# A change to a kernel

A Trainium2 kernel in raw Bass. Each change is traced through the code before it is run; then its result is given, and at the end why.

## The inputs

From the reference program:

~~~python
kernel_name = 'mk_seq_preln_d2_jaxref_r4_515e0a'
~~~

The reference program's inputs, by name, type and shape:

~~~text
L0_attn_x: float32 [4, 1024, 256]
L0_attn_W_in: float32 [256, 1024]
L0_attn_W_A: float32 [512, 16]
L0_attn_W_B: float32 [512, 16]
L0_attn_W_C: float32 [512, 16]
L0_attn_W_out: float32 [512, 256]
L0_attn_norm_w: float32 [512]
L0_ffn_gate_w: float32 [8, 256]
L0_ffn_gate_b: float32 [8]
L0_ffn_w1: float32 [8, 256, 512]
L0_ffn_b1: float32 [8, 512]
L0_ffn_w2: float32 [8, 512, 256]
L0_ffn_b2: float32 [8, 256]
L1_attn_W_qkv: float32 [768, 256]
L1_attn_W_o: float32 [256, 256]
L1_ffn_Wr: float32 [256, 16]
L1_ffn_Wg: float32 [16, 256, 128]
L1_ffn_Wu: float32 [16, 256, 128]
L1_ffn_Wd: float32 [16, 128, 256]
L1_ffn_Sg: float32 [256, 256]
L1_ffn_Su: float32 [256, 256]
L1_ffn_Sd: float32 [256, 256]
~~~

## The kernel

This version passes the check below. Parts that the changes do not touch are left out, as marked.

~~~python
import concourse.bass as bass
from concourse import mybir
from contextlib import ExitStack
FP32 = mybir.dt.float32
FP32R = mybir.dt.float32r
BF16 = mybir.dt.bfloat16
U32 = mybir.dt.uint32
ALU = mybir.AluOpType
ACT = mybir.ActivationFunctionType
AXX = mybir.AxisListType.X
P = 128
H = P // 2
BATCH, SEQ, DM = 4, 1024, 256
TOK = BATCH * SEQ
NT = TOK // P
TPB = SEQ // P
KD = DM // P
# ... lines 18 to 32 left out
    def wait(self):
        self.eng.wait_ge(self.sem, self.base + self.k)
# ... lines 35 to 42 left out
def wait(eng, sem, value):
    if not isinstance(value, int) or value > 0:
        eng.wait_ge(sem, value)
# ... lines 46 to 65 left out
def constants(nc, sb, early, sem):
    c = {}
    c["ident"] = ident = sb("ident", [P, P])
# ... lines 69 to 81 left out
    with nc.Block() as block:
        @block.gpsimd
        def _(pool):
            fills = ((ident, 0.0), (neg_tri, -1.0), (neg_suf, -1.0), (neg_one, -1.0), (one, 1.0),
# ... lines 86 to 89 left out
            nc.gpsimd.affine_select(out=ident[:], in_=ident[:], compare_op=ALU.not_equal, fill=1.0, base=0,
# ... lines 91 to 110 left out
G = 2
NG = NT // G
def front(nc, sb, pb, sem, c, x_in, w_in_dram, w_abc_dram, w_out_dram, norm_w_dram, x1_dram, w_gate_dram, gate_b_dram,
          gathered, kept, E, fetch):
    ident, mhalf, one, neg_one, causal4 = c["ident"], c["mhalf"], c["one"], c["neg_one"], c["causal4"]
# ... lines 116 to 126 left out
    w_gate = sb("w_gate", [P, KD, E])
# ... lines 128 to 133 left out
    xn = sb("xn", [P, B4, DM])
    xnt = sb("xnt", [P, 2, KD, P])
# ... lines 136 to 166 left out
    logits = sb("logits", [P, B4, E])
# ... lines 168 to 175 left out
    both = sb("both", [P, B4 + 1, E], BF16)
# ... lines 177 to 183 left out
    earlier = sb("earlier", [P, P], BF16)
# ... lines 185 to 197 left out
    ps_h = [pb(f"ps_h{h}", [P, DI]) for h in range(2)]
    ps_y = pb("ps_y", [P, KI, P])
    ps_o = pb("ps_o", [P, DM + 1])
    ps_ta = pb("ps_ta", [P, 4, P])
    ps_tb = pb("ps_tb", [P, 4, P])
    ps_s = pb("ps_s", [P, B4, P])
    ps_m = pb("ps_m", [P, DI])
    ps_cum = ps_m[:, 0:5 * S4 + 1]
    ps_abc = ps_m[:, 336:336 + 3 * NS]
    ps_logits = ps_m[:, 384:384 + B4 * E].rearrange("p (b e) -> p b e", e=E)
    ps_rank = ps_m[:, 416:416 + (B4 + 1) * E]
    ps_list = ps_s[:, 0:2, :]
# ... lines 210 to 223 left out
    (r_ln_steps, r_var_ready, r_rstd_ready, r_xn_ready, rt_done, r_xnt_ready, logits_done, logits_taken, sort_steps, soft_steps,
     shifted_ready, exp_ready, top_steps, both_ready, rank_done, row_ready, place_steps, pos_ready, kept_ready, list_steps,
     entry_ready, list_done, list_ready, padded) = (sem("p_" + n) for n in (
        "r_ln_steps", "r_var_ready", "r_rstd_ready", "r_xn_ready", "rt_done", "r_xnt_ready", "logits_done", "logits_taken",
# ... lines 228 to 238 left out
    def live(ch):
        return 0 <= ch < C
    with nc.Block() as block:
        @block.sync
        def _(sp):
# ... lines 244 to 255 left out
            sp.dma_start(w_gate[:], w_gate_dram.rearrange("(k p) n -> p k n", p=P)).then_inc(w_gate_loaded, 16)
# ... lines 257 to 266 left out
            for e0 in range(0, E, 4):
                rows = nc.values_load_multi_w_load_instructions(
                    pad_row[0:1, e0:e0 + 4], engines=[sp.engine], min_val=0, max_val=(E - 1) * CAP + TOK,
                    skip_runtime_bounds_check_because="a row is a region's start and a count of at most all tokens")[1]
# ... lines 271 to 276 left out
        def _(pool):
# ... lines 278 to 283 left out
            def gate(k, b):
                n = B4 * k + b
                pool.wait_ge(gated_ready, n + 1)
                pool.wait_ge(sig_ready, 2 * n + 2)
                nc.gpsimd.tensor_tensor(xi[:, k % 2, b, :], xi[:, k % 2, b, :], sig_z[:, n % 2, :],
                                        ALU.mult).then_inc(xi_ready, 1)
# ... lines 290 to 314 left out
            for k in range(C + 3):
                q, r, u = k - 1, k - 2, k - 3
                if live(k):
                    gate(k, 0)
                if live(r):
                    rsqrt_x1(r)
                if live(k):
                    gate(k, 1)
                    gate(k, 2)
# ... lines 324 to 329 left out
                if live(k):
                    gate(k, 3)
# ... lines 332 to 346 left out
        def _(dve):
# ... lines 348 to 363 left out
            def normalise_x(k, b):
# ... lines 365 to 367 left out
                nc.vector.tensor_scalar(xn[:, b, :], x_t[:, k % 3, b, :], mean_var[:, b, 0:1], rstd[:, b:b + 1],
                                        ALU.subtract, ALU.mult).then_inc(xn_ready, 1)
            def gate(k, b):
                n = B4 * k + b
                dve.wait_ge(sig_ready, 2 * n + 1)
                wait(dve, st_done, k - 1)
                nc.vector.tensor_tensor(xi[:, k % 2, b, :], ps_h[0][:], sig_a[:, n % 2, :], ALU.mult).then_inc(gated_ready, 1)
# ... lines 375 to 431 left out
            def sort(r):
                sort_chain.at(r)
                dve.wait_ge(logits_done, r + 1)
                nc.vector.tensor_tensor(logits[:], ps_logits, gate_b[:].unsqueeze(1).broadcast_to([P, B4, E]),
                                        ALU.add).then_inc(logits_taken, 1)
                dve.wait_ge(logits_taken, r + 1)
                for b in range(B4):
                    sort_chain.step(nc.vector.max(best[:, b, :], logits[:, b, :]))
# ... lines 440 to 443 left out
            def choose(r):
                top_chain.at(r)
                for b in range(B4):
                    top_chain.step(nc.vector.max_index(best_at[:, b, :], best[:, b, :], logits[:, b, :]))
# ... lines 448 to 485 left out
            for k in range(C + 3):
# ... lines 487 to 493 left out
                if live(k):
                    gate(k, 0)
                if live(u):
                    choose(u)
                if live(k):
                    gate(k, 1)
# ... lines 500 to 504 left out
                if live(k):
                    gate(k, 2)
# ... lines 507 to 520 left out
                if live(k):
                    gate(k, 3)
# ... lines 523 to 567 left out
            nc.vector.tensor_copy(tile_list[:], ps_list[0:1, :, 0:n_list]).then_inc(list_ready, 1)
# ... lines 569 to 571 left out
        def _(act):
            def copy_x(k, b):
# ... lines 574 to 576 left out
                nc.scalar.activation(xnt[:, n % 2], ps_ta[:, 0:KD, :], ACT.Copy).then_inc(xnt_ready, 1)
# ... lines 578 to 587 left out
            def copy_xi(k, b):
# ... lines 589 to 591 left out
                nc.scalar.activation(xit[:, n % 2], ps_ta[:], ACT.Copy).then_inc(xit_ready, 1)
            def copy_abc(k, b):
# ... lines 594 to 596 left out
                nc.scalar.activation(abc[:, k % 2, b, :], ps_abc, ACT.Copy).then_inc(abc_ready, 1)
# ... lines 598 to 614 left out
            def copy_bxt(q):
                act.wait_ge(bxt_done, q + 1)
                wait(act, s_done, q)
                nc.scalar.activation(bxt[:], ps_tb[:, 0, :], ACT.Copy).then_inc(bxt_ready, 1)
            def copy_c0(q):
                act.wait_ge(c0_done, q + 1)
                nc.scalar.activation(c0t[:], ps_tb[:], ACT.Copy).then_inc(c0_ready, 1)
            def copy_c1(q):
                act.wait_ge(c1_done, q + 1)
                nc.scalar.activation(c1t[:], ps_tb[:, :, H:P], ACT.Copy).then_inc(c1_ready, 1)
            def copy_cp(q):
                act.wait_ge(cp_done, q + 1)
                wait(act, y_done, B4 * q)
                nc.scalar.activation(cpt[:], ps_tb[:], ACT.Copy).then_inc(cp_ready, 1)
            def take(q, b):
# ... lines 630 to 632 left out
                nc.scalar.activation(ys[:, n % 2], ps_y[:], ACT.Copy).then_inc(ys_ready, 1)
# ... lines 634 to 636 left out
            def copy_x1(r, kd):
                act.wait_ge(rt_done, 2 * r + kd + 1)
                wait(act, logits_done, r)
                nc.scalar.activation(r_xnt[:, kd], ps_tb[:], ACT.Copy).then_inc(r_xnt_ready, 1)
# ... lines 641 to 704 left out
        def _(pe):
            def turn_x(k, b):
# ... lines 707 to 714 left out
                for j in range(KD):
                    last = nc.tensor.transpose(ps_ta[:, j, :], xn[:, b, j * P:(j + 1) * P], ident[:])
                last.then_inc(tx_done, 1)
            def go_in(k, b, h):
# ... lines 719 to 724 left out
                for j in range(KD):
                    last = nc.tensor.matmul(ps_h[h][:], xnt[:, n % 2, j, :], w_in[:, j, h * DI:(h + 1) * DI],
                                            start=(j == 0), stop=(j == KD - 1))
                last.then_inc(xz_done, 1)
            def turn_xi(k, b):
# ... lines 730 to 735 left out
                for j in range(KI):
                    last = nc.tensor.transpose(ps_ta[:, j, :], xi[:, k % 2, b, j * P:(j + 1) * P], ident[:])
# ... lines 738 to 750 left out
            def cumulate(q):
                pe.wait_ge(ea_ready, q + 1)
                wait(pe, logits_taken, q - 1)
# ... lines 754 to 757 left out
            def turn_bx(q):
# ... lines 759 to 763 left out
                nc.tensor.transpose(ps_tb[:, 0, :], bx[:].rearrange("p b n -> p (b n)"), ident[:]).then_inc(bxt_done, 1)
            def turn_c0(q):
                pe.wait_ge(bx_ready, 5 * q + 2)
                pe.wait_ge(bxt_ready, q + 1)
                for b in range(B4):
                    last = nc.tensor.transpose(ps_tb[:, b, :], masked(diag["c0"], b), ident[:])
                last.then_inc(c0_done, 1)
            def turn_c1(q):
                pe.wait_ge(bx_ready, 5 * q + 3)
                pe.wait_ge(c0_ready, q + 1)
                for b in range(B4):
                    last = nc.tensor.transpose(ps_tb[:, b, :], masked(diag["c1"], b), ident[:])
# ... lines 776 to 781 left out
            def turn_cp(q):
                pe.wait_ge(bx_ready, 5 * q + 4)
                for b in range(B4):
                    last = nc.tensor.transpose(ps_tb[:, b, :], masked(diag["p"], b), ident[:])
# ... lines 786 to 811 left out
            def turn_x1(r, kd):
# ... lines 813 to 818 left out
                for b in range(B4):
                    if kd == 0:
                        pe.wait_ge(r_xn_ready, B4 * r + b + 1)
                    last = nc.tensor.transpose(ps_tb[:, b, :], r_xn[:, r % 2, b, kd * P:(kd + 1) * P], ident[:])
                last.then_inc(rt_done, 1)
            def weigh(r, half):
                if half == 0:
# ... lines 826 to 830 left out
                    else:
                        pe.wait_ge(logits_taken, r)
# ... lines 833 to 836 left out
                for b in range(half * 2, half * 2 + 2):
                    for kd in range(KD):
                        last = nc.tensor.matmul(ps_logits[:, b, :], r_xnt[:, kd, b, :], w_gate[:, kd, :],
# ... lines 840 to 842 left out
            def rank(u):
                pe.wait_ge(both_ready, u + 1)
                if live(u + 3):
                    pe.wait_ge(abc_ready, B4 * (u + 3) + 2)
                elif u + 3 > C:
                    pe.wait_ge(logits_taken, u + 1)
                tiles = both[:].rearrange("p b e -> p (b e)")
                nc.tensor.matmul(ps_rank, earlier[:], tiles, start=True, stop=False)
                for j in range(1, B4 + 1):
                    last = nc.tensor.matmul(ps_rank[:, j * E:], all_ones[:], tiles[:, 0:(B4 + 1 - j) * E], start=False, stop=(j == B4))
                last.then_inc(rank_done, 1)
            pe.wait_ge(w_in_loaded, 16)
            turn_x(0, 0)
            for k in range(C + 3):
# ... lines 857 to 906 left out
                if live(u):
                    rank(u)
# ... lines 909 to 933 left out
            for i in range(2):
                last = nc.tensor.matmul(ps_list[0:1, i, :], entry[:, i:i + 1], ident[:], start=True, stop=True)
            last.then_inc(list_done, 1)
RING = 6
def run_experts(nc, sb, pb, sem, c, name, E, gathered, outputs, kept, up, down, weights, late, by_row=False):
    ident = c["ident"]
# ... lines 940 to 943 left out
    relu = b_up is not None
# ... lines 945 to 956 left out
    ps_x = pb(name + "ps_x", [P, KD, P])
    ps_h = [pb(f"{name}ps_h{s}", [P, width]) for s in range(2)]
    ps_ht = [pb(f"{name}ps_ht{s}", [P, blocks, P]) for s in range(2)]
    ps_y = [pb(f"{name}ps_y{s}", [P, DM]) for s in range(2)]
    x_loaded = [sem(f"{name}x_loaded{s}") for s in range(RING)]
    stored = [sem(f"{name}stored{s}") for s in range(RING)]
    xt_done, xt_ready, h_done, sig_ready, gated, h_ready, ht_done, ht_ready, y_done, y_ready = (sem(name + n) for n in (
        "xt_done", "xt_ready", "h_done", "sig_ready", "gated", "h_ready", "ht_done", "ht_ready", "y_done", "y_ready"))
    def entries(eng, t, what, top):
        n = min(4, n_list - t)
        return nc.values_load_multi_w_load_instructions(
            tiles[0:1, what, t:t + n], engines=[eng.engine], min_val=0, max_val=top,
            skip_runtime_bounds_check_because="every entry of the list is a minimum with this bound, or made from one")[1]
    def live(t):
        return 0 <= t < n_list
    with nc.Block() as block:
# ... lines 973 to 999 left out
        def _(pe):
# ... lines 1001 to 1003 left out
            def turn_x(t):
                pe.wait_ge(x_loaded[t % RING], 16 * (t // RING) + 16)
                wait(pe, xt_ready, t)
                for j in range(KD):
                    last = nc.tensor.transpose(ps_x[:, j, :], x_t[:, t % RING, j * P:(j + 1) * P], ident[:])
                last.then_inc(xt_done, 1)
            def go_up(t):
                pe.wait_ge(xt_ready, t + 1)
                wait(pe, h_ready, t - 1)
                for j in range(KD):
                    last = nc.tensor.matmul(ps_h[t % 2][:], xt[:, t % 2, j, :], w_up[:, j, bass.ts(expert[t], width)],
                                            start=(j == 0), stop=(j == KD - 1))
                last.then_inc(h_done, 1)
            def turn_h(t):
                pe.wait_ge(h_ready, t + 1)
                wait(pe, ht_ready, t - 1)
                for j in range(blocks):
                    last = nc.tensor.transpose(ps_ht[t % 2][:, j, :], h[:, t % 2, j * P:(j + 1) * P], ident[:])
# ... lines 1022 to 1031 left out
            for i in range(n_list + 3):
                if live(i):
                    turn_x(i)
                if live(i - 1):
                    go_up(i - 1)
# ... lines 1037 to 1043 left out
        def _(dve):
# ... lines 1045 to 1057 left out
            def finish(t):
                dve.wait_ge(y_done, t + 1)
                wait(dve, stored[t % RING], 16 * (t // RING))
                if b_down is not None:
# ... lines 1062 to 1079 left out
        def _(act):
            def copy_x(t):
                act.wait_ge(xt_done, t + 1)
                wait(act, h_done, t - 1)
                nc.scalar.activation(xt[:, t % 2], ps_x[:], ACT.Copy).then_inc(xt_ready, 1)
# ... lines 1085 to 1088 left out
            def copy_h(t):
                act.wait_ge(ht_done, t + 1)
                wait(act, y_done, t - 1)
                nc.scalar.activation(ht[:, t % 2], ps_ht[t % 2][:], ACT.Relu if relu else ACT.Copy).then_inc(ht_ready, 1)
# ... lines 1093 to 1107 left out
def project_qkv(nc, sb, pb, sem, c, x_dram, outputs, kept, sum_dram, w_qkv_dram, rope_dram, qkt_dram, v_dram, fetch):
    ident, mhalf = c["ident"], c["mhalf"]
    J = 4
    TG = J * P
# ... lines 1112 to 1129 left out
    xn = sb("d_xn", [P, J, DM])
    xnt = sb("d_xnt", [P, KD, TG])
# ... lines 1132 to 1136 left out
    ps_xnt = pb("d_ps_xnt", [P, KD, TG])
    ps_v = pb("d_ps_v", [P, J, DM])
    ps_qk = [pb(f"d_ps_qk{i}", [P, TG]) for i in range(NB)]
# ... lines 1140 to 1156 left out
    def live(g):
        return 0 <= g < groups
    with nc.Block() as block:
# ... lines 1160 to 1287 left out
        def _(act):
            act.wait_ge(w_loaded, 16)
            for n in range(NB):
                which, odd = n // 2, n % 2
                nc.scalar.activation(w_qk[:, :, n, :], w[:, :, which * DM + odd:(which + 1) * DM:2], ACT.Copy).then_inc(w_ready, 1)
            for n in range(NB):
                act.wait_ge(turn_done, n + 1)
                nc.scalar.activation(turn[:, n // 2, bass.ts(n % 2, TG)], ps_qk[n][:], ACT.Copy).then_inc(turn_ready, 1)
            def normalise(g):
                act.wait_ge(bias_ready, g + 1)
                wait(act, xnt_done, KD * g)
                for j in range(J):
                    nc.scalar.activation(xn[:, j, :], x2[:, g % 2, j, :], ACT.Identity, bias=bias[:, j:j + 1],
                                         scale=rstd[:, j:j + 1]).then_inc(xn_ready, 1)
            def copy_xn(g):
                for kd in range(KD):
                    act.wait_ge(xnt_done, KD * g + kd + 1)
                    wait(act, v_done, J * g)
                    nc.scalar.activation(xnt[:, kd, :], ps_xnt[:, kd, :], ACT.Copy).then_inc(xnt_ready, 1)
            def copy_v(g):
                for h in range(2):
# ... lines 1309 to 1311 left out
                    nc.scalar.activation(v_t[:, g % 2, 2 * h:2 * h + 2, :], ps_v[:, 2 * h:2 * h + 2, :], ACT.Copy).then_inc(v_ready, 1)
            def round_qk(g, n):
# ... lines 1314 to 1319 left out
                nc.scalar.activation(hi[:, g % 2, n, :], qk[:, n, :], ACT.Copy).then_inc(hi_ready, 1)
# ... lines 1321 to 1342 left out
        def _(pe):
            pe.wait_ge(spread_ready, 2)
            for n in range(NB):
                for i in range(J):
                    last = nc.tensor.transpose(ps_qk[n][:, bass.ts(i, P)], spread[:, n // 2, J * (n % 2) + i, :], ident[:])
                last.then_inc(turn_done, 1)
            def transpose_x(g):
                wait(pe, xnt_ready, KD * g)
                for kd in range(KD):
                    for j in range(J):
                        if kd == 0:
                            pe.wait_ge(xn_ready, J * g + j + 1)
                        last = nc.tensor.transpose(ps_xnt[:, kd, bass.ts(j, P)], xn[:, j, kd * P:(kd + 1) * P], ident[:])
                    last.then_inc(xnt_done, 1)
            def project_turned(g):
                for n in range(NB):
# ... lines 1359 to 1361 left out
                    for kd in range(KD):
                        if n == 0:
                            pe.wait_ge(xnt_ready, KD * g + kd + 1)
                        last = nc.tensor.matmul(ps_qk[n][:], w_qk[:, kd, n, :], xnt[:, kd, :], start=(kd == 0), stop=(kd == KD - 1))
                    last.then_inc(qk_done, 1)
            def project_v(g):
                for j in range(J):
                    wait(pe, v_ready, 2 * (g - 1) + j // 2 + 1)
                    for kd in range(KD):
                        last = nc.tensor.matmul(ps_v[:, j, :], xnt[:, kd, bass.ts(j, P)], w[:, kd, QK:3 * DM], start=(kd == 0), stop=(kd == KD - 1))
# ... lines 1372 to 1389 left out
def attention(nc, sb, pb, sem, c, q_first, k_first, first_loaded, qkt_dram, v_dram, heads_dram, inv_dram, fetch):
    ident = c["ident"]
# ... lines 1392 to 1411 left out
    ps_s = [pb(f"t_ps_s{i}", [P, STC]) for i in range(RS)]
    ps_st = [pb(f"t_ps_st{i}", [P, STC]) for i in range(RT)]
    ps_o = pb("t_ps_o", [P, 2 * QW])
# ... lines 1415 to 1477 left out
    def live(p):
        return 0 <= p < pairs
    with nc.Block() as block:
# ... lines 1481 to 1583 left out
        def _(act):
            def negate(p):
# ... lines 1586 to 1588 left out
                nc.scalar.activation(neg_max[:, p % 2, :], ps_max(p), ACT.Copy, scale=-1.0).then_inc(neg_ready, 1)
# ... lines 1590 to 1596 left out
            def take_out(p):
# ... lines 1598 to 1600 left out
                nc.scalar.activation(att[:, p % 2, :], ps_o[:], ACT.Copy).then_inc(att_ready, 1)
# ... lines 1602 to 1613 left out
        def _(pe):
            def bank_free(p, x):
                n = place_in_ring[p, x] - RS
                if n >= 0:
                    q, y = ring[n]
                    if y is None:
# ... lines 1620 to 1632 left out
            def transpose_max(p):
                bank_free(p, None)
                pe.wait_ge(piece_ready, NP * p + NP)
                nc.tensor.transpose(ps_max(p), row_max[:, p % 2, :], ident[:]).then_inc(maxt_done, 1)
# ... lines 1637 to 1662 left out
            def keep_busy(i, width):
                nc.tensor.matmul(ps_st[i % 2][:, 0:width], ident[:], c["causal4"][:, 0:width // P, :], start=True, stop=True)
# ... lines 1665 to 1689 left out
def back(nc, sb, pb, sem, c, E, heads_dram, inv_dram, res_dram, gathered, w_o_dram, w_gate_dram, total, xnt,
         shared, kept, fetch):
    ident, mhalf = c["ident"], c["mhalf"]
# ... lines 1693 to 1695 left out
    R, X = 3, 5
    w_o = sb("k_w_o", [P, KD, DM])
    w_gate = sb("k_w_gate", [P, KD, E])
    sums = sb("k_sums", [P, P])
    inv = sb("k_inv", [P, P])
    headst = sb("k_headst", [P, R, KD, G * P])
    inv_t = sb("k_inv_t", [P, R, KD, G * P])
    scaled = sb("k_scaled", [P, 2, KD, G * P])
    res = sb("k_res", [P, R, G, DM])
    stats = sb("k_stats", [P, G, 6])
    mean_var = sb("k_mean_var", [P, 2, G, 2])
    var_eps = sb("k_var_eps", [P, 2, G])
    rstd = sb("k_rstd", [P, 2, G])
    bias = sb("k_bias", [P, 2, G])
    xn = sb("k_xn", [P, X, G, 2, DM + 1])
    token = sb("k_token", [P, NT, 2])
    logits = sb("k_logits", [P, NT, E])
    best_at = sb("k_best_at", [P, G, 8], U32)
    hot = sb("k_hot", [P, G, 2, E])
    both = sb("k_both", [P, G + 1, E], BF16)
    free_row = sb("k_free_row", [P, E])
    row = sb("k_row", [P, G, E])
    hot_row = sb("k_hot_row", [P, G, 2, E])
    pos = sb("k_pos", [P, NT, 2], U32)
    experts = kept["experts"]
    zeros = sb("k_zeros", [P, DM + 1])
    earlier = sb("k_earlier", [P, P], BF16)
    all_ones = sb("k_all_ones", [P, P], BF16)
    region = sb("k_region", [P, E])
    count = sb("k_count", [P, E])
    count_i = sb("k_count_i", [P, E], U32)
    n_tiles = sb("k_n_tiles", [P, E])
    one_e = sb("k_one_e", [P, E])
    end = sb("k_end", [P, E])
    place_no = sb("k_place_no", [P, 1])
    room = sb("k_room", [P, E])
    passed = sb("k_passed", [P, 2, E])
    sums_of = sb("k_sums_of", [P, 2])
    entry = sb("k_entry", [P, 2])
    pad_row = sb("k_pad_row", [1, E], U32)
# ... lines 1736 to 1742 stand in the diff
    sh = sb("k_sh", [P, FB, G * P])
    ps_g = pb("k_ps_g", [P, FB, G * P])
    ps_u = pb("k_ps_u", [P, FB, G * P])
    g_done, u_done, sig_ready, gated, h_ready, y_done, y_added = (sem("n_" + n) for n in (
        "g_done", "u_done", "sig_ready", "gated", "h_ready", "y_done", "y_added"))
    ps_rank = ps_r[:, 0:(G + 1) * E]
    ps_list = ps_l[:, DM:2 * DM].rearrange("p (i n) -> p i n", n=P)
    (w_o_loaded, w_loaded, sums_loaded, inv_ready, inv_stored, set_up, scaled_ready, wo_done, x_ready, ln_steps, var_ready,
     rstd_ready, bias_ready, xn_ready, xt_done, xt_ready, logits_done,
     logits_taken, best_ready, top_steps, both_ready, rank_done, row_ready, place_steps, pos_ready, shifted_ready,
     exp_ready, list_steps, entry_ready, list_done, list_ready, padded) = (sem("n_" + n) for n in (
        "w_o_loaded", "w_loaded", "sums_loaded", "inv_ready", "inv_stored", "set_up", "scaled_ready", "wo_done", "x_ready",
        "ln_steps", "var_ready", "rstd_ready", "bias_ready", "xn_ready", "xt_done", "xt_ready", "logits_done", "logits_taken", "best_ready", "top_steps", "both_ready", "rank_done",
        "row_ready", "place_steps", "pos_ready", "shifted_ready", "exp_ready", "list_steps", "entry_ready", "list_done",
        "list_ready", "padded"))
    x_loaded = [sem(f"n_x_loaded{s}") for s in range(R)]
    scattered = [sem(f"n_scattered{s}") for s in range(X)]
    places_written, spare_written = sem("n_places_written"), sem("n_spare_written")
    def live(g):
        return 0 <= g < NG
    def going_up(tick):
# ... lines 1764 to 1769 stand in the diff
            def load(g):
                s, batch, w = g % R, g // 4, g % 4
                if g == NG - 4:
                    sp.wait_ge(inv_stored, 16)
                wait(sp, x_ready, g - R + 1)
                pairs = slice(batch * PAIRS, (batch + 1) * PAIRS)
                for kd, part in ((0, 3 - w), (1, w)):
                    cols = slice(kd * QW, (kd + 1) * QW)
                    sp.dma_start(headst[:, s, kd, :], heads_dram[pairs, part * 32:part * 32 + HD, cols]).then_inc(x_loaded[s], 16)
                    sp.dma_start(inv_t[:, s, kd, :], inv_dram[pairs, part:part + 1, cols]
                                 .broadcast_to([PAIRS, HD, QW])).then_inc(x_loaded[s], 16)
                sp.dma_start(res[:, s], res_dram[g * G * P:(g + 1) * G * P, :].rearrange("(j p) n -> p j n", p=P)).then_inc(x_loaded[s], 16)
            load(0)
            load(1)
            load(2)
            sp.dma_start(sums[:], sums_of_batch(heads_dram, BATCH - 1)).then_inc(sums_loaded, 16)
            for g in range(3, NG):
                if g == 7:
                    sp.wait_ge(inv_ready, 1)
                    sp.dma_start(inverse_of_batch(inv_dram, BATCH - 1), inv[:]).then_inc(inv_stored, 16)
                load(g)
            sp.wait_ge(set_up, 11)
            sp.wait_ge(spare_written, 1)
            for e in range(E):
                sp.dma_start(gathered[E * CAP + e * P:E * CAP + (e + 1) * P, :], zeros[:]).then_inc(padded, 16)
            sp.wait_ge(list_ready, 1)
            for e0 in range(0, E, 4):
                rows = nc.values_load_multi_w_load_instructions(
                    pad_row[0:1, e0:e0 + 4], engines=[sp.engine], min_val=0, max_val=(E - 1) * CAP + TOK,
                    skip_runtime_bounds_check_because="a row is a region's start and a count of at most all tokens")[1]
                for at in rows:
                    sp.dma_start(gathered[bass.ds(at, P), :], zeros[:]).then_inc(padded, 16)
            sp.wait_ge(padded, 32 * E)
        @block.gpsimd
        def _(pool):
# ... lines 1805 to 1821 left out
            def scatter(g, j):
# ... lines 1823 to 1825 left out
                for i in range(2):
                    nc.gpsimd.indirect_dma_start(
                        out=gathered[:, :], out_offset=bass.IndirectOffsetOnAxis(ap=pos[:, g * G + j, i:i + 1], axis=0),
                        in_=xn[:, g % X, j, i, :], in_offset=None).then_inc(scattered[g % X], 16)
# ... lines 1830 to 1835 left out
                    scatter(tick - 3, 1)
            for s in range(X):
                pool.wait_ge(scattered[s], 32 * G * len(range(s, NG, X)))
        @block.vector
        def _(dve):
            norm_chain = Chain(dve, ln_steps, 2 * G)
            top_chain = Chain(dve, top_steps, 2 * G + 2)
            place_chain = Chain(dve, place_steps, 2)
            def invert():
                dve.wait_ge(sums_loaded, 16)
                nc.vector.reciprocal(inv[:], sums[:]).then_inc(inv_ready, 1)
            def scale(g):
                dve.wait_ge(x_loaded[g % R], 80 * (g // R) + 80)
                wait(dve, wo_done, g - 1)
                nc.vector.tensor_tensor(scaled[:, g % 2], headst[:, g % R], inv_t[:, g % R], ALU.mult).then_inc(scaled_ready, 1)
            def add_res(g):
                dve.wait_ge(wo_done, g + 1)
                nc.vector.tensor_tensor(total[:, g * G:(g + 1) * G], res[:, g % R], ps_wo[g % 2][:], ALU.add).then_inc(x_ready, 1)
            def measure(g):
                dve.wait_ge(x_ready, g + 1)
                norm_chain.at(g)
                for j in range(G):
                    norm_chain.step(nc.vector.bn_stats(stats[:, j, :], total[:, g * G + j, :]))
                norm_chain.wait()
                for j in range(G):
                    norm_chain.step(nc.vector.bn_aggr(mean_var[:, g % 2, j, :], stats[:, j, :]))
                norm_chain.wait()
                nc.vector.tensor_scalar(var_eps[:, g % 2], mean_var[:, g % 2, :, 1], LN_EPS, None, ALU.add).then_inc(var_ready, 1)
            def centre(g):
                dve.wait_ge(rstd_ready, g + 1)
                wait(dve, xn_ready, G * (g - 1))
                nc.vector.scalar_tensor_tensor(out=bias[:, g % 2], in0=mean_var[:, g % 2, :, 0], scalar=-1.0, in1=rstd[:, g % 2],
                                               op0=ALU.mult, op1=ALU.mult).then_inc(bias_ready, 1)
            def choose(g):
# ... lines 1870 to 1876 stand in the diff
                    top_chain.step(nc.vector.max(best[:, t, :], logits[:, t, :]))
                top_chain.wait()
                for j, t in enumerate(tiles):
                    top_chain.step(nc.vector.max_index(best_at[:, j, :], best[:, t, :], logits[:, t, :]))
                top_chain.wait()
                top_chain.link(nc.vector.tensor_copy(best_all[:, these, :], best_at[:, :, 0:2]))
                top_chain.link(nc.vector.tensor_tensor(hot[:].rearrange("p j i e -> p (j i) e"),
                                                       experts[:].unsqueeze(1).broadcast_to([P, 2 * G, E]),
                                                       best_all[:, these, :].rearrange("p j i -> p (j i)").unsqueeze(2).broadcast_to([P, 2 * G, E]),
                                                       ALU.is_equal))
                wait(dve, rank_done, g)
                nc.vector.tensor_tensor(both[:, 0:G], hot[:, :, 0, :], hot[:, :, 1, :], ALU.add).then_inc(both_ready, 1)
            def gate(k):
                dve.wait_ge(sig_ready, k + 1)
                nc.vector.tensor_tensor(sh[:], ps_g[:], sh[:], ALU.mult).then_inc(gated, 1)
                dve.wait_ge(gated, k + 1)
                dve.wait_ge(u_done, k + 1)
                nc.vector.tensor_tensor(sh[:], ps_u[:], sh[:], ALU.mult).then_inc(h_ready, 1)
            def add_shared(k):
                dve.wait_ge(y_done, k + 1)
                dve.wait_ge(xn_ready, G * (k + 1))
                these = total[:, k * G:(k + 1) * G]
                nc.vector.tensor_tensor(these, these, ps_g[:],
                                        ALU.add).then_inc(y_added, 1)
            def place(g):
                place_chain.at(g)
                dve.wait_ge(rank_done, g + 1)
                wait(dve, row_ready, 2 * g)
                nc.vector.tensor_tensor(row[:], free_row[:].unsqueeze(1).broadcast_to([P, G, E]),
                                        ps_rank[:, 0:G * E].rearrange("p (j e) -> p j e", e=E), ALU.add).then_inc(row_ready, 1)
                dve.wait_ge(row_ready, 2 * g + 1)
                nc.vector.tensor_tensor(free_row[:], free_row[:], ps_rank[:, G * E:(G + 1) * E], ALU.add).then_inc(row_ready, 1)
                place_chain.link(nc.vector.tensor_tensor(hot_row[:], hot[:], row[:].unsqueeze(2).broadcast_to([P, G, 2, E]), ALU.mult))
                place_chain.link(nc.vector.reduce_sum(pos_f_all[:, g * G:(g + 1) * G, :], hot_row[:], AXX))
                nc.vector.tensor_copy(pos[:, g * G:(g + 1) * G, :], pos_f_all[:, g * G:(g + 1) * G, :]).then_inc(pos_ready, 1)
            scale(0)
            scale(1)
            dve.wait_ge(set_up, 11)
            for tick in range(NG + 2):
# ... lines 1916 to 1921 stand in the diff
                    centre(tick)
                if live(tick + 2):
                    scale(tick + 2)
                if tick == 2:
                    invert()
                if tick == NG + 1:
                    nc.vector.tensor_tensor(soft[:], logits[:], best[:, :, 0:1].broadcast_to([P, NT, E]), ALU.subtract).then_inc(shifted_ready, 1)
# ... lines 1929 to 1938 stand in the diff
            nc.vector.tensor_copy(pad_row[:], free_row[0:1, :]).then_inc(list_ready, 1)
            chain.link(nc.vector.tensor_tensor(count[:], free_row[:], region[:], ALU.subtract))
            chain.link(nc.vector.tensor_scalar(count_i[:], count[:], float(P - 1), None, ALU.add))
            chain.link(nc.vector.tensor_scalar(count_i[:], count_i[:], P.bit_length() - 1, None, ALU.logical_shift_right))
            chain.link(nc.vector.tensor_copy(n_tiles[:], count_i[:]))
            chain.step(nc.vector.tensor_scalar(room[:], n_tiles[:], -float(P), float(CAP), ALU.mult, ALU.add))
            chain.link(nc.vector.tensor_tensor_scan(end[:], one_e[:], n_tiles[:], 0.0, ALU.mult, ALU.add))
            chain.link(nc.vector.tensor_scalar(passed[:, 0], end[:], place_no[:], None, ALU.is_le))
            chain.link(nc.vector.tensor_tensor(passed[:, 1], passed[:, 0], room[:], ALU.mult))
            chain.link(nc.vector.reduce_sum(sums_of[:], passed[:], AXX))
            nc.vector.tensor_scalar(entry[:, 0:1], sums_of[:, 0:1], float(E - 1), None, ALU.min).then_inc(entry_ready, 1)
            nc.vector.scalar_tensor_tensor(out=entry[:, 1:2], in0=place_no[:], scalar=float(P), in1=sums_of[:, 1:2], op0=ALU.mult,
                                           op1=ALU.add).then_inc(entry_ready, 1)
            dve.wait_ge(list_done, 1)
            nc.vector.tensor_copy(tile_list[:], ps_list[0:1, :, 0:n_list]).then_inc(list_ready, 1)
            dve.wait_ge(list_ready, 2)
        @block.scalar
        def _(act):
            for kd in range(KD):
                act.dma_start(w_o[:, kd, :], w_o_dram.rearrange("(u e) n -> u e n", e=2 * HD)[:, kd * HD:(kd + 1) * HD, :]).then_inc(w_o_loaded, 16)
            act.dma_start(w_gate[:], w_gate_dram.rearrange("(k p) n -> p k n", p=P)).then_inc(w_loaded, 16)
            def normalise(g):
                act.wait_ge(bias_ready, g + 1)
                if g >= X:
                    act.wait_ge(scattered[g % X], 32 * G * (g // X))
                for j in range(G):
                    nc.scalar.activation(xn[:, g % X, j, :, 0:DM], total[:, g * G + j, :].unsqueeze(1).broadcast_to([P, 2, DM]), ACT.Identity,
                                         bias=bias[:, g % 2, j:j + 1], scale=rstd[:, g % 2, j:j + 1]).then_inc(xn_ready, 1)
                if g == 0:
                    act.wait_ge(set_up, 11)
                nc.scalar.activation(xn[:, g % X, :, :, DM], token[:, g * G:(g + 1) * G, :], ACT.Copy).then_inc(places_written, 1)
            def copy_x(g):
                act.wait_ge(xt_done, g + 1)
                nc.scalar.activation(xnt[:, :, g * G * P:(g + 1) * G * P], ps_xnt[g % 2][:], ACT.Copy).then_inc(xt_ready, 1)
            def sigmoid(k):
                act.wait_ge(g_done, k + 1)
                wait(act, y_done, k)
                nc.scalar.activation(sh[:], ps_g[:], ACT.Sigmoid).then_inc(sig_ready, 1)
            for g in range(NG):
                if g == 2:
                    fetch(act)
                normalise(g)
                copy_x(g)
                if going_up(g + 1) is not None:
                    sigmoid(going_up(g + 1))
            act.wait_ge(shifted_ready, 2)
            nc.scalar.activation(soft[:], soft[:], ACT.Exp).then_inc(exp_ready, 1)
            nc.scalar.activation(soft_best[:], soft_best[:], ACT.Exp).then_inc(exp_ready, 1)
            act.wait_ge(exp_ready, 2)
        @block.tensor
        def _(pe):
            def attend(g):
                pe.wait_ge(scaled_ready, g + 1)
                wait(pe, x_ready, g - 1)
                for j in range(G):
                    for kd in range(KD):
                        last = nc.tensor.matmul(ps_wo[g % 2][:, j, :], scaled[:, g % 2, kd, j * P:(j + 1) * P], w_o[:, kd, :],
                                                start=(kd == 0), stop=(kd == KD - 1))
                last.then_inc(wo_done, 1)
            def turn_x(g):
                wait(pe, xt_ready, g - 1)
                for j in range(G):
                    pe.wait_ge(xn_ready, G * g + j + 1)
                    for kd in range(KD):
                        last = nc.tensor.transpose(ps_xnt[g % 2][:, kd, j * P:(j + 1) * P], xn[:, g % X, j, 0, kd * P:(kd + 1) * P], ident[:])
# ... lines 2004 to 2013 stand in the diff
                pe.wait_ge(both_ready, g + 1)
                tiles = both[:].rearrange("p j e -> p (j e)")
                nc.tensor.matmul(ps_rank, earlier[:], tiles, start=True, stop=False)
                for j in range(1, G + 1):
                    last = nc.tensor.matmul(ps_rank[:, j * E:], all_ones[:], tiles[:, 0:(G + 1 - j) * E], start=False, stop=(j == G))
                last.then_inc(rank_done, 1)
            def go_up(k):
                cols = slice(k * G * P, (k + 1) * G * P)
                if k == 0:
                    pe.wait_ge(shared_loaded, 48)
                wait(pe, y_added, k)
                for f in range(FB):
                    for kd in range(KD):
                        last = nc.tensor.matmul(ps_g[:, f, :], w_up[:, kd, f * P:(f + 1) * P], xnt[:, kd, cols], start=(kd == 0), stop=(kd == KD - 1))
                last.then_inc(g_done, 1)
                for f in range(FB):
                    for kd in range(KD):
                        last = nc.tensor.matmul(ps_u[:, f, :], w_up[:, kd, FS + f * P:FS + (f + 1) * P], xnt[:, kd, cols],
                                                start=(kd == 0), stop=(kd == KD - 1))
                last.then_inc(u_done, 1)
            def go_down(k):
                pe.wait_ge(h_ready, k + 1)
                for j in range(G):
                    for f in range(FB):
                        last = nc.tensor.matmul(ps_g[:, j, :], sh[:, f, j * P:(j + 1) * P], w_down[:, f, :], start=(f == 0), stop=(f == FB - 1))
                last.then_inc(y_done, 1)
            pe.wait_ge(w_o_loaded, 32)
            attend(0)
            for tick in range(NG + 2):
                if live(tick + 1):
# ... lines 2044 to 2059 stand in the diff
            last.then_inc(list_done, 1)
def finish(nc, sb, pb, sem, c, outputs, kept, total, xnt, weights, out_dram):
    w_up, w_down, w_loaded = weights
    FB = FS // P
    R = 4
    ye = sb("f_ye", [P, R, 2, G, DM])
    y = sb("f_y", [P, 2, G, DM])
    sig = sb("f_sig", [P, 2, FB, G * P])
    act_g = sb("f_act_g", [P, 2, FB, G * P])
    ht = sb("f_ht", [P, 2, FB, G * P])
    ps_g = [pb(f"f_ps_g{s}", [P, FB, G * P]) for s in range(2)]
    ps_u = [pb(f"f_ps_u{s}", [P, FB, G * P]) for s in range(2)]
    ps_y = [pb(f"f_ps_y{s}", [P, G, DM]) for s in range(2)]
    g_done, u_done, y_done, sig_ready, gated, h_ready, one_added, two_added, summed = (sem("f_" + n) for n in (
        "g_done", "u_done", "y_done", "sig_ready", "gated", "h_ready", "one_added", "two_added", "summed"))
    loaded = [sem(f"f_loaded{s}") for s in range(R)]
    stored = [sem(f"f_stored{s}") for s in range(2)]
    NS = NG - SHARED_BACK
    order = []
    for k in range(NS + 1):
        order += [k] if k < SHARED_BACK else []
        order += [SHARED_BACK + k - 1] if k else []
    turn = {g: q for q, g in enumerate(order)}
    def live(k):
        return 0 <= k < NS
    with nc.Block() as block:
        @block.vector
        def _(dve):
            def gate(k):
                dve.wait_ge(sig_ready, k + 1)
                nc.vector.tensor_tensor(act_g[:, k % 2], ps_g[k % 2][:], sig[:, k % 2], ALU.mult).then_inc(gated, 1)
                dve.wait_ge(gated, k + 1)
                dve.wait_ge(u_done, k + 1)
                wait(dve, y_done, k - 1)
                nc.vector.tensor_tensor(ht[:, k % 2], ps_u[k % 2][:], act_g[:, k % 2], ALU.mult).then_inc(h_ready, 1)
# ... lines 2095 to 2113 left out
            for k in range(NS + 1):
                if live(k):
                    gate(k)
# ... lines 2117 to 2148 left out
        def _(pe):
            def go_up(k):
                cols = slice((SHARED_BACK + k) * G * P, (SHARED_BACK + k + 1) * G * P)
                for f in range(FB):
                    for kd in range(KD):
                        last = nc.tensor.matmul(ps_g[k % 2][:, f, :], w_up[:, kd, f * P:(f + 1) * P],
                                                xnt[:, kd, cols], start=(kd == 0), stop=(kd == KD - 1))
                last.then_inc(g_done, 1)
                wait(pe, h_ready, k - 1)
                for f in range(FB):
                    for kd in range(KD):
                        last = nc.tensor.matmul(ps_u[k % 2][:, f, :], w_up[:, kd, FS + f * P:FS + (f + 1) * P],
                                                xnt[:, kd, cols], start=(kd == 0), stop=(kd == KD - 1))
                last.then_inc(u_done, 1)
# ... lines 2163 to 2171 left out
            for k in range(NS + 1):
                if live(k):
                    wait(pe, gated, k - 1)
                    go_up(k)
                if live(k - 1):
                    go_down(k - 1)
def build(nc, x, w_in, w_abc, w_out, norm_w, gate_w, gate_b, w1, b1, w2, b2, w_qkv, w_o, rope, w_route, w_gu, w_d,
# ... lines 2179 to 2196 left out
        return {"E": E, "pos": sb("pos_all", [P, NT, 2], U32), "prob": sb("prob_all", [P, NT, 2]),
                "tiles": sb("tile_list", [1, 2, 2 * NT + E - 1], U32), "best_at": sb("best_all", [P, NT, 2]),
                "pos_f": sb("pos_f_all", [P, NT, 2]), "moved": sb("moved", [P, E]), "shift": sb("shift", [P, NT, 2]),
                "experts": sb("experts", [P, E])}
# ... lines 2201 to 2206 left out
    with ExitStack() as whole:
        keep = lambda n, s, d=FP32: whole.enter_context(nc.sbuf_tensor(n, s, d))
        sem = lambda n: whole.enter_context(nc.semaphore(n))
# ... lines 2210 to 2240 left out
        kept.update(best=wsb("r1_best", [P, NT, 8]), soft=wsb("r1_soft", [P, NT, E1]), soft_best=wsb("r1_soft_best", [P, NT, 2]),
                    sum=wsb("r1_soft_sum", [P, NT]), inv=wsb("r1_soft_inv", [P, NT]), steps=Chain(nc.vector, sem("r1_settled"), 3))
# ... lines 2243 to 2251 left out
    steps, E = kept["steps"], kept["E"]
# ... lines 2253 to 2336 left out
~~~

## The check

Each version is built for the chip and then run in the instruction-level simulator with its race detector on. The run must end, and the outputs must be finite and agree with the reference within bounds. A version can fail by a data race, a semaphore race, a deadlock, NaN or inf, wrong values, a read of memory that it has not written, or a refusal by the build. The simulator fills memory that was never written with NaN and refuses most reads of bytes that still belong to an earlier tile.

## Change 1, to the kernel above

~~~diff
--- before.py
+++ after.py
@@ -1736,7 +1736,7 @@
     ps_wo = [pb(f"k_ps_wo{s}", [P, G, DM]) for s in range(2)]
     ps_xnt = [pb(f"k_ps_xnt{s}", [P, KD, G * P]) for s in range(2)]
     ps_l = pb("k_ps_l", [P, 2 * DM])
-    ps_logits = ps_l[:, 0:G * E].rearrange("p (j e) -> p j e", e=E)
+    ps_logits = [ps_l[:, s * G * E:(s + 1) * G * E].rearrange("p (j e) -> p j e", e=E) for s in range(2)]
     ps_r = pb("k_ps_r", [P, 2 * DM])
     w_up, w_down, shared_loaded = shared
     FB = FS // P
@@ -1764,6 +1764,8 @@
         return (tick - FIRST_SHARED) // 2 if tick >= FIRST_SHARED and (tick - FIRST_SHARED) % 2 == 0 and tick < FIRST_SHARED + 2 * SHARED_BACK else None
     def coming_down(tick):
         return going_up(tick - 1)
+    def adding(tick):
+        return going_up(tick - 2)
     with nc.Block() as block:
         @block.sync
         def _(sp):
@@ -1870,7 +1872,7 @@
                 tiles = range(g * G, (g + 1) * G)
                 these = slice(g * G, (g + 1) * G)
                 dve.wait_ge(logits_done, g + 1)
-                nc.vector.tensor_copy(logits[:, these, :], ps_logits).then_inc(logits_taken, 1)
+                nc.vector.tensor_copy(logits[:, these, :], ps_logits[g % 2]).then_inc(logits_taken, 1)
                 top_chain.at(g)
                 dve.wait_ge(logits_taken, g + 1)
                 for t in tiles:
@@ -1916,6 +1918,10 @@
                 if live(tick):
                     add_res(tick)
                     measure(tick)
+                if coming_down(tick) is not None:
+                    gate(coming_down(tick))
+                if adding(tick) is not None:
+                    add_shared(adding(tick))
                 if live(tick - 2):
                     choose(tick - 2)
                 if live(tick):
@@ -1929,10 +1935,6 @@
                     nc.vector.tensor_tensor(soft_best[:], best[:, :, 0:2], best[:, :, 0:1].broadcast_to([P, NT, 2]), ALU.subtract).then_inc(shifted_ready, 1)
                 if live(tick - 2):
                     place(tick - 2)
-                if going_up(tick) is not None:
-                    gate(going_up(tick))
-                if coming_down(tick) is not None:
-                    add_shared(coming_down(tick))
             chain = Chain(dve, list_steps, 9)
             chain.at(0)
             dve.wait_ge(row_ready, 2 * NG)
@@ -2004,10 +2006,10 @@
                 last.then_inc(xt_done, 1)
             def weigh(g):
                 pe.wait_ge(xt_ready, g + 1)
-                wait(pe, logits_taken, g)
+                wait(pe, logits_taken, g - 1)
                 for j in range(G):
                     for kd in range(KD):
-                        last = nc.tensor.matmul(ps_logits[:, j, :], xnt[:, kd, (g * G + j) * P:(g * G + j + 1) * P], w_gate[:, kd, :],
+                        last = nc.tensor.matmul(ps_logits[g % 2][:, j, :], xnt[:, kd, (g * G + j) * P:(g * G + j + 1) * P], w_gate[:, kd, :],
                                                 start=(kd == 0), stop=(kd == KD - 1))
                 last.then_inc(logits_done, 1)
             def rank(g):
@@ -2044,16 +2046,16 @@
                     attend(tick + 1)
                 if live(tick - 1):
                     turn_x(tick - 1)
-                if live(tick - 2):
-                    rank(tick - 2)
+                if going_up(tick) is not None:
+                    go_up(going_up(tick))
                 if live(tick - 1):
                     if tick == 1:
                         pe.wait_ge(w_loaded, 16)
                     weigh(tick - 1)
-                if going_up(tick) is not None:
-                    go_up(going_up(tick))
                 if coming_down(tick) is not None:
                     go_down(coming_down(tick))
+                if live(tick - 2):
+                    rank(tick - 2)
             pe.wait_ge(entry_ready, 2)
             for i in range(2):
                 last = nc.tensor.matmul(ps_list[0:1, i, :], entry[:, i:i + 1], ident[:], start=True, stop=True)
~~~

### Trace

1. The diff, hunk by hunk.
- `ps_logits` becomes two views of `ps_l`, columns `s*G*E` to `(s+1)*G*E`.
- `adding(tick)` is new and means `going_up(tick - 2)`.
- `choose` copies from `ps_logits[g % 2]`.
- DVE `gate` and `add_shared` move ahead of `choose`; gate(k) runs one tick later, and so does add_shared(k).
- The old DVE calls at the end of the tick are removed.
- PE `weigh` waits for `logits_taken` g - 1 instead of g, and writes `ps_logits[g % 2]`.
- PE `go_up` moves before `weigh`, and `rank` moves to the end of the tick.

2. Space and banks. `ps_l = pb("k_ps_l", [P, 2 * DM])` is 512 fp32 per partition, 2048 bytes, exactly one bank. `ps_wo` (2), `ps_xnt` (2), `ps_l` and `ps_r` are one bank each, and no PSUM tensor is added. Both logits slots lie from column 0 up to 4E, and `ps_list` starts at column 256. Both slots are therefore in the same bank on the same 128 partitions; only the columns differ.

3. Do the `start` flags of one slot spoil the other? Each (g, j) accumulation finishes its `kd` loop before the next starts on the same engine. The Trainium skill's PSUM page says that a first matmul clears the written bits of the bank but leaves its data. A finished slot keeps its values, so accumulation is sound.

4. Are the bytes of a slot protected? weigh(2) reuses slot 0 and waits for `logits_taken` 1, the increment of choose(0)'s copy. weigh(3) waits for 2, and weigh(15) for 14, the copy of choose(13), which read slot 1. Per byte, the reuse is closed by `wait(pe, logits_taken, g - 1)`.

5. Is the bank protected? In the old code weigh(g) waited for `logits_taken` g, so choose(g-1) had finished reading `ps_l`. Now take g = 1 at PE tick 2. Its waits are `pe.wait_ge(xt_ready, 2)` and `wait(pe, logits_taken, 0)`, and the latter emits nothing because of `value > 0`. On DVE at tick 2, choose(0) waits for `logits_done` 1, which weigh(0) gave at PE tick 1, and then reads slot 0 from `ps_l`. PE writes slot 1 of that bank at the same stage.

6. Does another chain order the two? Before weigh(1), PE tick 2 runs attend(3), which needs `scaled_ready` 4 and `x_ready` 2. scale(3) is issued at DVE tick 1, and `x_ready` 2 comes from add_res(1), also DVE tick 1. turn_x(1) needs normalise(1), which rests on centre(1) of DVE tick 1. copy_x(1) follows turn_x(1). None of these waits for choose(0), which is at DVE tick 2. A go_up there, if any, waits only on `shared_loaded` or on `y_added`, and `add_shared` precedes `choose` in the tick.

7. The reverse direction: does choose(0) finish before weigh(1), or wait for it? Its wait is `logits_done` 1, satisfied by weigh(0) alone. The DVE work ahead of it is add_res(2) and measure(2), needing attend(2) of PE tick 1, plus any shared work. None of these needs weigh(1). rank(0), which needs choose(0)'s `both_ready`, now stands after weigh(1). In the old order rank(tick-2) preceded weigh(tick-1) and would also have ordered choose(tick-2) before it; that closure is gone too.

8. A middle trip, PE tick 8: weigh(7) waits for `logits_taken` 6, from choose(5). choose(6) at DVE tick 8 reads slot 0, while weigh(7) writes slot 1. rank(5), last in PE tick 7, needs choose(5) only. The last pair is weigh(15) against choose(14) at tick 16, the same. Every trip from g = 1 to 15 has a TensorE write and a VectorE read of one bank and the same quadrants with no order. The PSUM page says disjoint columns of one bank do not help: these two engines must be kept apart by bank and quadrant.

9. Deadlock on the moved work? Let T be the tick of go_up(k).
- go_up(k) needs add_shared(k-1) at DVE tick T, which needs go_down(k-1) of PE tick T-1.
- sigmoid(k) follows copy_x(T-1), which needs turn_x(T-1), ahead of go_up(k) on PE.
- gate(k) at DVE T+1 needs `sig_ready` and `u_done`, both reached from PE tick T.
- go_down(k) at PE T+1 needs gate(k), which comes before choose(T-1).
- rank(T-1) comes last at PE T+1 and needs choose(T-1); place(T-1) follows it on DVE.

No cycle appears.

10. Shared buffers. sigmoid(k) waits for `y_done` k before overwriting `sh`. go_up(k+1) waits for `y_added` k+1 before overwriting `ps_g` and `ps_u`. add_shared(k) still waits for `xn_ready` G(k+1) before altering `total`. These hold.

11. Does go_up read `xnt` early? It formerly stood behind weigh(T-1), so groups up to T-1 were ready. Now weigh(T-2) covers groups up to T-2. With T = FIRST_SHARED + 2k this suffices when FIRST_SHARED is at least 2. That constant is in left-out lines, as is SHARED_BACK, which decides whether the last `adding` falls within tick 17. Neither supports a verdict.

12. Weighing: the only fault that rests wholly on printed lines is the unordered sharing of the `ps_l` bank, first met at tick 2 by weigh(1) and choose(0), and repeated on every later group. Bytes, flags and waits otherwise hold. The forecast is a data race in the form of a PSUM bank conflict; a pass would need the checker to judge only bytes.

Verdict before the run: it fails with a data race (chance of passing: 23 in 100).

### Result

The version failed with a data race.

~~~text
PsumBankConflict: PSUM bank conflict (core 0): PE WRITE(k_ps_l) and the earlier DVE READ(k_ps_l) both use PSUM bank 4, partitions 0-31, and nothing orders them: the earlier instruction is DVE instruction #2572 and engine PE is only synchronized with DVE instructions through #2565.
Prior Instruction I-23090 : DVE TensorCopy wait:S[n_logits_done]>=1 out=[dt.float32@k_logits_set:[[512, 128], [1, 32]]] in=[dt.float32@k_ps_l_set:[[512, 128], [1, 32]]]  update:S[n_logits_taken]++1
Current Instruction I-23953 :  PE Matmult wait:S[n_xt_ready]>=2 out=[dt.float32@k_ps_l_set+32:[[512, 128], [1, 16]]] in=[dt.float32@k_w_gate_set:[[32, 128], [1, 16]], dt.float32@xnt_all_set+256:[[8192, 128], [1, 128]]] start_tensor_calc=True stop_tensor_calc=False tile_size=(128, 128) tile_position=(0, 0) 
~~~

## Trying a fix

Steps 5 to 8 found it: bank 4 is `k_ps_l`; DVE #2572 is choose(0)'s copy; the PE write at +32 is weigh(1), synchronized only through #2565. Slot 1 needs `ps_r`'s bank, and odd weighs then need place(g-2)'s `row_ready`, because `ps_rank` is read there.

~~~diff
--- before.py
+++ after.py
@@ -1737,6 +1737,6 @@
     ps_xnt = [pb(f"k_ps_xnt{s}", [P, KD, G * P]) for s in range(2)]
     ps_l = pb("k_ps_l", [P, 2 * DM])
-    ps_logits = [ps_l[:, s * G * E:(s + 1) * G * E].rearrange("p (j e) -> p j e", e=E) for s in range(2)]
     ps_r = pb("k_ps_r", [P, 2 * DM])
+    ps_logits = [bank[:, s * DM:s * DM + G * E].rearrange("p (j e) -> p j e", e=E) for s, bank in enumerate((ps_l, ps_r))]
     w_up, w_down, shared_loaded = shared
     FB = FS // P
@@ -2008,4 +2008,6 @@
                 pe.wait_ge(xt_ready, g + 1)
                 wait(pe, logits_taken, g - 1)
+                if g % 2 == 1:
+                    wait(pe, row_ready, 2 * (g - 1))
                 for j in range(G):
                     for kd in range(KD):
~~~

Neighbouring groups now use different banks. In `ps_r`, weigh(g) follows place(g-2), while choose(g) follows place(g-1) and hence rank(g-1). Columns stay disjoint and each accumulation group closes before the next. The new wait points to DVE tick g from PE tick g+1, so no cycle appears, and no PSUM is added. The left-out `FIRST_SHARED` and `SHARED_BACK` remain the main risk, since the last `adding` must fall by tick 17. Chance of passing: 85 in 100.

The patched version passed the check.

The pass bears out the bank conflict, and the patch cures it: slots and banks now alternate together. The new `row_ready` wait was not tested alone; by the code it is needed for each odd g above 1 whose tick has no `go_up(k)` with k of at least 1, since nothing else there orders `weigh(g)` after `place(g-2)`. Where such a `go_up(k)` comes before `weigh(g)`, its wait for `y_added` already reaches `add_shared(k-1)`, which follows `place(g-2)` on DVE. Which ticks those are rests on the left-out `FIRST_SHARED` and `SHARED_BACK`. It gives up that overlap only for the odd groups that need it, while `weigh(g)` stays free of `choose(g-1)`. The patched version was not run on a chip.

## Why change 1 failed

The deciding rule is the PSUM page of the Trainium skill: TensorE and VectorE must be kept apart by bank and quadrant, and disjoint columns do not help. Before the change, `wait(pe, logits_taken, g)` ordered the two, and `rank(tick - 2)`, needing `both_ready`, also stood before `weigh`. A run on the chip would go wrong when the accesses overlap in time: the page gives error 1004 and wrong read data.

The trace in hindsight. Steps 5 to 7 decided it, and they hold. The printed numbers agree with the trace: `G * E` = 32 gives E = 16, so both slots of the failing version fill columns 0 to 63, as step 2's "4E" says. Step 11 rested on the left-out `FIRST_SHARED` and `SHARED_BACK`; the patched version keeps that order and passed in the simulator, which settles it there. It also keeps the reordered shared work of step 9, and its run ended, so that order did not deadlock there.

To carry over. When a PSUM buffer is doubled so that its reuse wait can be loosened by one trip, check that the two slots are in different banks, or in different quadrants of one bank, and list any ordering that a moved instruction such as `rank` used to give. If a slot moves into a bank with other users, order it against those too.
